# A change to a kernel

A Trainium2 kernel in raw Bass. Each change is traced through the code before it is run; then its result is given, and at the end why.

## The inputs

From the reference program:

~~~python
kernel_name = 'mk_xattn_ffn_d1_seqx_r8_17efa5'
~~~

The reference program's inputs, by name, type and shape:

~~~text
x: float32 [32, 64, 512]
ctx_4096: float32 [32, 64, 512]
L0_xattn_Wq: float32 [64, 64]
L0_xattn_bq: float32 [64]
L0_xattn_Wk: float32 [64, 64]
L0_xattn_bk: float32 [64]
L0_xattn_Wv: float32 [64, 64]
L0_xattn_bv: float32 [64]
L0_xattn_Wo: float32 [64, 64]
L0_xattn_bo: float32 [64]
L0_ffn_qweight: int32 [64, 512]
L0_ffn_qzeros: int32 [4, 64]
L0_ffn_scales: float16 [4, 512]
L0_ffn_g_idx: int32 [512]
L0_ffn_bias: float16 [512]
~~~

## The kernel

This version passes the check below. Parts that the changes do not touch are left out, as marked.

~~~python
from contextlib import ExitStack
import concourse.bass as bass
from concourse import mybir
F32 = mybir.dt.float32
BF16 = mybir.dt.bfloat16
F16 = mybir.dt.float16
I32 = mybir.dt.int32
ALU = mybir.AluOpType
ACT = mybir.ActivationFunctionType
AX = mybir.AxisListType
P = 128
B, C, T = 32, 64, 512
H, WIN = 8, 16
HD = C // H
HH = H // 2
PAIRS = 2
NB = 2 * PAIRS
STEPS = B // NB
QB = 16
KB = 32
NU = T // QB
LEFT = WIN // 2
TP = (NU - 1) * QB + KB
OCT = 8
NQ = NU // 4
SLOTS = 8
GROUPS, IN_F, OUT_F = 4, 512, 512
NIB = 8
KC = IN_F // P
EPS = 1e-5
MASKED = -1e30
SUM_LAG, NORM_LAG = 1, 2
TURN_LAG, REST_LAG, VALUE_LAG = 4, 5, 6
S_BANKS = 3
LEVELS = 5
LAST_ON_BANK = {0: 6, 1: 7, 2: 5}
class Step:
    def __init__(self, i, k):
        self.i, self.k = i, k
        self.par = k % 2
    def after(self, per, event=0):
        return self.i * (2 * per) + (self.k * per + event + 1)
    def before(self, per):
        return self.i * (2 * per) + self.k * per
    def shift(self, d):
        return Step(self.i, self.k + d)
def run_steps(eng, step):
    step(Step(0, 0), False, False, True, True)
    step(Step(0, 1), False, True, True, True)
    with eng.Fori(0, (STEPS - 4) // 2) as i:
        step(Step(i, 2), True, True, True, True)
        step(Step(i, 3), True, True, True, True)
    step(Step(0, STEPS - 2), True, True, True, True)
    step(Step(0, STEPS - 1), True, True, True, False)
    step(Step(0, STEPS), True, True, False, False)
    step(Step(0, STEPS + 1), True, False, False, False)
def lagged(s, lag, cur, done, at):
    if s >= lag:
        return [(at, s - lag)] if cur else []
    return [(at.shift(-1), s - lag + SLOTS)] if done else []
def build(nc, x, ctx_in, wq, bq, wk, bk, wv, bv, wo, bo, qweight, qzeros, scales, g_idx, bias, out):
# ... lines 62 to 64 left out
    with ExitStack() as es:
        def sb(name, shape, dt=F32):
            return es.enter_context(nc.sbuf_tensor(name, shape, dt))
        def ps(name):
            return es.enter_context(nc.psum_tensor(name, [P, 512], F32))
        def sem(name):
            return es.enter_context(nc.semaphore(name))
        x_sb = sb("x_sb", [P, PAIRS, T])
        c_sb = sb("c_sb", [P, PAIRS, T])
# ... lines 74 to 76 left out
        xn = sb("xn", [P, PAIRS, T])
        q32 = sb("q32", [P, T])
        k32 = sb("k32", [P, T])
        q_parts = sb("q_parts", [P, 2, PAIRS, T], F16)
        k_parts = [sb(f"k_parts{i}", [P, 2, PAIRS, TP], F16) for i in range(2)]
        q_diag = [sb(f"q_diag{i}", [P, 2 * PAIRS * NU, H, QB], F16) for i in range(2)]
        v32 = sb("v32", [P, 2, TP])
        vt32 = sb("vt32", [P, 2 * NU * KB])
        v_parts = sb("v_parts", [P, 2, 2 * NU * KB], F16)
        v_diag = sb("v_diag", [P, 2 * 2, NU, HH, NB, HD], F16)
        row_max = sb("row_max", [P, S_BANKS, 16], BF16)
        probs = sb("probs", [P, NU // OCT, OCT, NB, KB])
# ... lines 89 to 91 left out
        pt = sb("pt", [P, 2, 2, 4, P], F16)
        att = sb("att", [P, NQ, 2, 64])
        xr_sb = sb("xr_sb", [P, PAIRS, T])
        x1 = sb("x1", [P, PAIRS, T])
        stats2 = sb("stats2", [P, PAIRS, 6])
        mean_var2 = sb("mean_var2", [P, PAIRS, 2])
        rstd2 = sb("rstd2", [P, PAIRS])
# ... lines 99 to 104 stand in the diff
        ff16 = sb("ff16", [P, PAIRS, T], F16)
        ffb = sb("ffb", [P, T], F16)
        wq_t = sb("wq_t", [P, P])
        wk_t = sb("wk_t", [P, P])
        wv_t = sb("wv_t", [P, P])
        wo_t = sb("wo_t", [P, 4, P])
        bq_sb = sb("bq_sb", [P, 1])
        bk_sb = sb("bk_sb", [P, 1])
        bv_sb = sb("bv_sb", [P, 2])
        bo_sb = sb("bo_sb", [P, 1])
        bias_sb = sb("bias_sb", [P, OUT_F], F16)
        ident = sb("ident", [P, P])
        ident16 = sb("ident16", [P, P], F16)
        minus_ident = sb("minus_ident", [P, P], BF16)
        row_pick = sb("row_pick", [P, P], BF16)
        window = sb("window", [P, 16, KB], BF16)
# ... lines 121 to 164 stand in the diff
        xr_in = sem("xr_in")
        stored = [sem(f"stored{i}") for i in range(PAIRS)]
        half_ready = sem("half_ready")
        x_stats = sem("x_stats")
        x_var = sem("x_var")
        x_rstd = sem("x_rstd")
        x1_stats = sem("x1_stats")
# ... lines 172 to 200 left out
        x1_ready = sem("x1_ready")
        x2_ready = sem("x2_ready")
        x2_main = sem("x2_main")
        x2_rest = sem("x2_rest")
        ft_done = sem("ft_done")
        ft_out = sem("ft_out")
        ff_done = sem("ff_done")
# ... lines 208 to 214 stand in the diff
            return view[bass.ds(at.i * 2 + at.k, 1), :, :, :].rearrange("n p q t -> (n p) q t")
        def bank_of_probs(k):
            return probs[:, k // 2, :, k % 2:NB:2, :]
        def half_of_blocks(tile, part):
            n = NU // 2 * KB
            return tile.rearrange("p (f c) -> p f c", f=2)[:, :, part * n:(part + 1) * n]
        def of_head(q, h):
            rows = slice(h * NB * HD, (h + 1) * NB * HD)
            return (att[rows, q, :, :].rearrange("p f (u t) -> p (f u) t", t=QB),
                    ps_o[rows, :].rearrange("p (a h t) -> p a h t", h=HH, t=QB)[:, :, h, :])
# ... lines 225 to 238 stand in the diff
            def store(at):
# ... lines 240 to 277 stand in the diff
                    load(Step(i, k))
                    load_residual(Step(i, k - 2))
                    store(Step(i, k - 3))
            load(Step(0, STEPS - 1))
            load_residual(Step(0, STEPS - 3))
            store(Step(0, STEPS - 4))
            load_residual(Step(0, STEPS - 2))
            store(Step(0, STEPS - 3))
            load_residual(Step(0, STEPS - 1))
            store(Step(0, STEPS - 2))
            store(Step(0, STEPS - 1))
            for pr in range(PAIRS):
# ... lines 290 to 301 stand in the diff
            def root(at, mv, var_done, rs, rs_done):
                pool.wait_ge(var_done, at.after(2, 1))
                pool.tensor_tensor(rs[:, :], mv[:, :, 1], eps[:, :], ALU.add).then_inc(rs_done, 1)
                pool.wait_ge(rs_done, at.after(2, 0))
                pool.tensor_tensor(rs[:, :], rs[:, :], minus_half[:, :], ALU.pow).then_inc(rs_done, 1)
            def rest_of_q(at, pr):
                pool.wait_ge(q_out, at.after(2, pr))
                if pr == 0:
                    pool.wait_ge(q_diag_ready, at.before(2))
                pool.tensor_tensor(q_parts[:, 1, pr, :], q32[:, :], q_parts[:, 0, pr, :],
                                   ALU.subtract).then_inc(q_rest, 1)
            def rest_of_k(at, pr):
                pool.wait_ge(k_out, at.after(2, pr))
                real = slice(LEFT, LEFT + T)
                pool.tensor_tensor(k_parts[at.par][:, 1, pr, real], k32[:, :],
                                   k_parts[at.par][:, 0, pr, real], ALU.subtract).then_inc(k_rest, 1)
            def rest_of_v(at, part):
                pool.wait_ge(v_main, at.after(2, part))
                pool.tensor_tensor(half_of_blocks(v_parts[:, 1, :], part), half_of_blocks(vt32[:, :], part),
                                   half_of_blocks(v_parts[:, 0, :], part), ALU.subtract).then_inc(v_rest, 1)
            def sum_rows(at, k):
                pool.wait_ge(exped, at.after(8, k))
                src, width, lo = bank_of_probs(k), KB // 2, 0
                for level in range(LEVELS):
# ... lines 326 to 328 left out
                    if level == LEVELS - 1:
                        if at.k > 0 or k >= 2:
                            pool.wait_ge(inverted, at.before(8) + k - 1)
                        dst = row_sum[:, k % 2, :].unsqueeze(2)
# ... lines 333 to 337 left out
                    pool.tensor_tensor(dst, a, b, ALU.add).then_inc(summing, 1)
                    lo += width
                    width //= 2
            def normalise(at, k):
# ... lines 342 to 344 left out
                pool.tensor_tensor(src, src, inv.unsqueeze(3).broadcast_to([P, OCT, PAIRS, KB]),
                                   ALU.mult).then_inc(normed, 1)
            def step(at, done2, done, cur, nxt):
                for s in range(SLOTS):
                    if nxt and s == 1:
                        root(at.shift(1), mean_var, x_var, rstd, x_rstd)
                    for st, k in lagged(s, SUM_LAG, cur, done, at):
                        sum_rows(st, k)
                    for st, k in lagged(s, NORM_LAG, cur, done, at):
                        normalise(st, k)
                    if done and s == 7:
                        root(at.shift(-1), mean_var2, x1_var, rstd2, x1_rstd)
                    if cur and s in (0, 6):
# ... lines 358 to 360 left out
                    if nxt and s in (4, 5):
                        rest_of_k(at.shift(1), s - 4)
            root(Step(0, 0), mean_var, x_var, rstd, x_rstd)
            for pr in range(PAIRS):
                rest_of_q(Step(0, 0), pr)
                rest_of_k(Step(0, 0), pr)
# ... lines 367 to 373 stand in the diff
                    act.wait_ge(q_rest, at.before(2) + pr)
                if at.k > 0 and pr == 0:
                    act.wait_ge(q_diag_ready, at.before(2))
                act.activation(q32[:, :], ps_m[0][:, :], ACT.Identity, bias=bq_sb[:, 0:1])
                act.activation(q_parts[:, 0, pr, :], ps_m[0][:, :], ACT.Identity,
                               bias=bq_sb[:, 0:1]).then_inc(q_out, 1)
            def k_taken_out(at, pr):
# ... lines 381 to 383 left out
                act.activation(k32[:, :], ps_m[1][:, :], ACT.Identity, bias=bk_sb[:, 0:1])
                act.activation(k_parts[at.par][:, 0, pr, LEFT:LEFT + T], ps_m[1][:, :], ACT.Identity,
                               bias=bk_sb[:, 0:1]).then_inc(k_out, 1)
            def v_half_out(at, half):
                act.wait_ge(v_done, at.after(2, half))
                act.wait_ge(vt_ready, at.before(2))
                act.activation(v32[:, half, LEFT:LEFT + T], ps_m[half][:, :], ACT.Identity,
                               bias=bv_sb[:, half:half + 1]).then_inc(v_out, 1)
            def main_of_v(at, part):
# ... lines 393 to 396 left out
                act.activation(half_of_blocks(v_parts[:, 0, :], part), half_of_blocks(vt32[:, :], part),
                               ACT.Copy).then_inc(v_main, 1)
            def exp_bank(at, k):
# ... lines 400 to 402 left out
                act.activation(bank_of_probs(k),
                               ps_s[k % S_BANKS][:, :].rearrange("p (u q w) -> p u q w", q=PAIRS, w=KB),
                               ACT.Exp, scale=float(HD) ** -0.5).then_inc(exped, 1)
            def main_of_probs(at, q):
# ... lines 407 to 409 left out
                act.activation(pt[:, q % 2, 0, :, :],
                               ps_t[q % 2][:, :].rearrange("p (u c) -> p u c", c=P), ACT.Copy).then_inc(p_main, 1)
            def take_out(at, q):
# ... lines 413 to 415 left out
                for h in range(HH):
                    op = act.activation(*of_head(q, h), ACT.Copy)
                op.then_inc(att_ready, 1)
            def main_of_x2(at, pr):
# ... lines 420 to 422 left out
                act.activation(x2_parts[:, pr, 0, :], x2[:, pr, :], ACT.Copy).then_inc(x2_main, 1)
            def x2_turned_out(at, pr):
# ... lines 425 to 427 left out
                act.activation(x2t[:, pr, :], ps_m[pr][:, :].bitcast(F16), ACT.Copy).then_inc(ft_out, 1)
            def ffn_out(at, pr):
# ... lines 430 to 432 left out
                act.activation(ff16[:, pr, :], ps_m[pr][:, :], ACT.Copy).then_inc(ff_out, 1)
            def step(at, done2, done, cur, nxt):
                for s in range(SLOTS):
# ... lines 436 to 438 left out
                    if cur and s in (0, 2):
# ... lines 440 to 451 left out
                    if cur:
                        exp_bank(at, s)
                    for st, q in lagged(s, TURN_LAG, cur, done, at):
                        main_of_probs(st, q)
                    for st, q in lagged(s, VALUE_LAG, cur, done, at):
                        take_out(st, q)
            for pr in range(PAIRS):
                q_taken_out(Step(0, 0), pr)
# ... lines 460 to 529 stand in the diff
                dve.wait_ge(stats_done, at.after(2, 1))
                dve.memset(gate[:, :], 0.0)
                for pr in range(PAIRS):
                    dve.bn_aggr(mv[:, pr, :], st[:, pr, :]).then_inc(var_done, 1)
            def normed_rows(at, src, dst, mv, rs, ready):
                for pr in range(PAIRS):
                    dve.tensor_scalar(dst[:, pr, :], src[:, pr, :], mv[:, pr, 0:1], rs[:, pr:pr + 1],
                                      ALU.subtract, ALU.mult).then_inc(ready, 1)
# ... lines 538 to 546 left out
            def q_diagonals(at, pr):
# ... lines 548 to 551 left out
                dst = q_diag[at.par][:, :, :, :].rearrange("p (a q u) h t -> p a q u h t", a=2, q=PAIRS)
                for h in range(H):
                    op = dve.tensor_scalar(dst[:, :, pr, :, h, :], src, head_of_row[:, h:h + 1], None, ALU.mult)
                op.then_inc(q_diag_ready, 1)
            def turn_v(at, half):
                dve.wait_ge(v_out, at.after(2, half))
                if half == 0:
                    dve.wait_ge(v_rest, at.before(2))
                keys = v32[:, half, :]
                src = bass.AP(keys.tensor, keys.offset, [keys.ap[0], [QB, NU], [1, KB]])
                dst = vt32[:, half * NU * KB:(half + 1) * NU * KB].rearrange("p (u c) -> p u c", c=KB)
                dve.transpose(dst, src).then_inc(vt_ready, 1)
            def v_diagonals(at, part, batches):
# ... lines 565 to 567 left out
                blocks = slice(part * NU // 2, (part + 1) * NU // 2)
                src = v_parts[:, :, :].rearrange("p a (f u h c) -> p (a f) u h c", f=2, h=HH, c=HD)[:, :, blocks]
                for b in batches:
                    op = dve.tensor_scalar(v_diag[:, :, blocks, :, b, :], src, batch_of_row[:, b:b + 1], None, ALU.mult)
                if batches[-1] == NB - 1:
                    op.then_inc(v_diag_ready, 1)
            def maxima(at, k):
                dve.wait_ge(scored, at.after(8, k))
                dve.tensor_reduce(row_max[:, k % S_BANKS, :],
                                  ps_s[k % S_BANKS][:, :].rearrange("p (c w) -> p c w", w=KB),
# ... lines 578 to 583 left out
            def rest_of_probs(at, q):
                dve.wait_ge(p_main, at.after(8, q))
                dve.tensor_tensor(pt[:, q % 2, 1, :, :], ps_t[q % 2][:, :].rearrange("p (u c) -> p u c", c=P),
                                  pt[:, q % 2, 0, :, :], ALU.subtract).then_inc(p_rest, 1)
            def residual(at, pr):
# ... lines 589 to 592 left out
                dve.scalar_tensor_tensor(x1[:, pr, :], ps_m[pr][:, :], bo_sb[:, 0:1], xr_sb[:, pr, :],
                                         ALU.add, ALU.add).then_inc(x1_ready, 1)
            def moments_x1(at, pr):
                dve.wait_ge(x1_ready, at.after(2, pr))
                statistics(pr, x1, stats2, x1_stats)
                if pr == PAIRS - 1:
                    aggregate(at, stats2, x1_stats, mean_var2, x1_var)
            def norm_x1(at):
                dve.wait_ge(x1_rstd, at.after(2, 1))
                normed_rows(at, x1, x2, mean_var2, rstd2, x2_ready)
            def rest_of_x2(at, pr):
                dve.wait_ge(x2_main, at.after(2, pr))
                dve.wait_ge(x2_ready, at.after(2, pr))
                dve.tensor_tensor(x2_parts[:, pr, 1, :], x2[:, pr, :], x2_parts[:, pr, 0, :],
                                  ALU.subtract).then_inc(x2_rest, 1)
            def outputs(at, pr):
                dve.wait_ge(ff_out, at.after(2, pr))
                dve.wait_ge(out_ready, at.before(2) + pr)
# ... lines 611 to 616 stand in the diff
                        maxima(at, s)
                    for st, q in lagged(s, REST_LAG, cur, done, at):
                        rest_of_probs(st, q)
                    for st, k in lagged(s, SUM_LAG, cur, done, at):
# ... lines 621 to 626 stand in the diff
                    if nxt and s == 1:
                        norm_x(at.shift(1))
                    if done and s in (0, 1):
                        v_diagonals(at.shift(-1), 1, (range(0, 1), range(1, NB))[s])
                    if cur and s in (2, 3):
                        v_diagonals(at, 0, (range(0, 2), range(2, NB))[s - 2])
# ... lines 633 to 635 left out
                        q_diagonals(at.shift(1), s - 4)
                    if done and s in (6, 7):
                        residual(at.shift(-1), s - 6)
                        moments_x1(at.shift(-1), s - 6)
                    if nxt and s in (6, 7):
                        turn_v(at.shift(1), s - 6)
# ... lines 642 to 649 stand in the diff
            turn_v(first, 1)
# ... lines 651 to 673 stand in the diff
                if at.k > 2:
                    pe.wait_ge(ff_out, at.shift(-3).after(2, pr))
            def project_q(at, pr):
                pe.wait_ge(xn_ready, at.after(2, pr))
                if pr == 0:
                    bank_free(at, 0)
                else:
                    pe.wait_ge(q_out, at.after(2, 0))
                pe.matmul(ps_m[0][:, :], wq_t[:, :], xn[:, pr, :], start=True, stop=True).then_inc(q_done, 1)
            def project_k(at, pr):
# ... lines 684 to 688 left out
                pe.matmul(ps_m[1][:, :], wk_t[:, :], c_sb[:, pr, :], start=True, stop=True).then_inc(k_done, 1)
            def project_v(at, half):
                pe.wait_ge(k_out if half else q_out, at.after(2, 1))
                for pr in range(PAIRS):
                    last = pe.matmul(ps_m[half][pr * 64:pr * 64 + 64, :], wv_t[:, half * 64:half * 64 + 64],
                                     c_sb[:, pr, :], start=True, stop=True)
                last.then_inc(v_done, 1)
            def scores(at, k):
                octet, side = k // 2, k % 2
                bank = ps_s[k % S_BANKS]
# ... lines 699 to 705 left out
                rows = slice(side * 64, side * 64 + 64)
                pe.matmul(bank[:, :], row_pick[rows, :],
                          window[rows, :, :].rearrange("p c w -> p (c w)"),
                          start=True, stop=False, skip_group_check=True)
                for u in range(OCT):
                    for pr in range(PAIRS):
                        blk = octet * OCT + u
                        cell = (u * PAIRS + pr) * KB
                        for qp, kp in ((0, 0), (0, 1), (1, 0)):
                            last = pe.matmul(bank[:, cell:cell + KB],
                                             q_diag[at.par][rows, (qp * PAIRS + pr) * NU + blk, :, :]
                                             .rearrange("p h t -> p (h t)"),
                                             k_parts[at.par][rows, kp, pr, blk * QB:blk * QB + KB],
                                             start=False, stop=False, skip_group_check=True)
                last.then_inc(scored, 1)
            def shift_scores(at, k):
                pe.wait_ge(maxed, at.after(8, k))
                pe.matmul(ps_s[k % S_BANKS][:, :].rearrange("p (c w) -> p c w", w=KB), minus_ident[:, :],
                          row_max[:, k % S_BANKS, :].unsqueeze(2).broadcast_to([P, 16, KB]),
                          start=False, stop=True, skip_group_check=True).then_inc(shifted, 1)
            def turn_probs(at, q):
# ... lines 727 to 732 stand in the diff
                                        ident[:, :])
                last.then_inc(turned, 1)
            def values(at, q):
                if q in (0, NQ // 2):
                    pe.wait_ge(v_diag_ready, at.after(2, q // (NQ // 2)))
                pe.wait_ge(p_rest, at.after(8, q))
                if at.k > 0 or q > 0:
                    pe.wait_ge(att_ready, at.before(8) + q)
                for half in range(2):
                    for j in range(4):
                        cell = (half * 4 + j) * 64
                        terms = ((0, 0), (0, 1), (1, 0))
                        for n, (vp, pp) in enumerate(terms):
                            last = pe.matmul(ps_o[:, cell:cell + 64],
                                             v_diag[:, vp * 2 + half, 4 * q + j, :, :, :]
                                             .rearrange("p h b c -> p (h b c)"),
                                             pt[:, q % 2, pp, j, half * 64:half * 64 + 64],
                                             start=n == 0, stop=n == len(terms) - 1)
                last.then_inc(valued, 1)
            def project_out(at, pr, nxt):
# ... lines 753 to 757 left out
                for half in range(2):
                    last = pe.matmul(ps_m[pr][:, :], wo_t[:, 2 * pr + half, :],
                                     att[:, :, half, :], start=half == 0, stop=half == 1)
                last.then_inc(wo_done, 1)
            def turn_x2(at, pr):
                pe.wait_ge(x2_rest, at.after(2, pr))
                for part in range(2):
                    for c in range(KC):
                        n = part * KC + c
                        last = pe.transpose(ps_m[pr][:, :].bitcast(F16)[:, n * P:(n + 1) * P],
                                            x2_parts[:, pr, part, c * P:(c + 1) * P], ident16[:, :])
                last.then_inc(ft_done, 1)
            def feed_forward(at, pr):
                pe.wait_ge(ft_out, at.after(2, pr))
                for n in range(2 * KC):
                    last = pe.matmul(ps_m[pr][:, :], x2t[:, pr, n * P:(n + 1) * P], w_ffn[:, n % KC, :],
                                     start=n == 0, stop=n == 2 * KC - 1)
                last.then_inc(ff_done, 1)
            def step(at, done2, done, cur, nxt):
                for s in range(SLOTS):
                    for st, q in lagged(s, VALUE_LAG, cur, done, at):
                        values(st, q)
                    if cur:
                        shift_scores(at, s)
                    for st, q in lagged(s, TURN_LAG, cur, done, at):
                        turn_probs(st, q)
                    if cur and s < SLOTS - 1:
# ... lines 785 to 790 stand in the diff
                    if done2 and s in (1, 2):
                        feed_forward(at.shift(-2), s - 1)
                    if nxt and s in (2, 3):
                        project_q(at.shift(1), s - 2)
                    if nxt and s in (3, 4):
                        project_k(at.shift(1), s - 3)
                    if nxt and s in (4, 5):
                        project_v(at.shift(1), s - 4)
# ... lines 799 to 812 stand in the diff
def kernel(**inputs):
    import numpy as _np
    import concourse.bacc as _bacc
    from concourse import mybir as _mybir
    from concourse.bass_utils import run_bass_kernel_spmd as _run
    nc = _bacc.Bacc("TRN2", target_bir_lowering=False, num_devices=1)
    arrays, args = {}, []
    for name in _INS:
        a = _np.ascontiguousarray(inputs[name])
        arrays[f"in_{name}"] = a
        args.append(nc.dram_tensor(f"in_{name}", a.shape, _mybir.dt.from_np(a.dtype), kind="ExternalInput").ap())
    result = nc.dram_tensor("result", (B, C, T), F32, kind="ExternalOutput").ap()
# ... lines 825 to 827 left out
~~~

## The check

Each version is built for the chip and then run in the instruction-level simulator with its race detector on. The run must end, and the outputs must be finite and agree with the reference within bounds. A version can fail by a data race, a semaphore race, a deadlock, NaN or inf, wrong values, a read of memory that it has not written, or a refusal by the build. The simulator fills memory that was never written with NaN and refuses most reads of bytes that still belong to an earlier tile. The race detector takes semaphore waits and drains, with what follows from them, as order. Queue order serves between TensorE's matmuls and transposes, except in the row-tile case below; on another engine it does not order a compute instruction's write after an earlier compute instruction's read, whatever the distance. It also counts as data races, when nothing orders them, two engines on one PSUM bank and 32-partition quadrant, reads included; two matmuls from different row tiles of one tiling mode into one bank and quadrant; and two Pool instructions in which different Q7 cores both read or both write the same 16 partitions, the cores being counted from each operand's start partition. A wait on an engine's compute instruction covers its earlier compute instructions. Most reads of SBUF or PSUM bytes last written under another tensor's name are refused, padding included.

## Change 1, to the kernel above

~~~diff
--- before.py
+++ after.py
@@ -99,6 +99,7 @@
         minus_half = sb("minus_half", [P, PAIRS])
         eps = sb("eps", [P, PAIRS])
         gate = sb("gate", [P, 1])
+        shift_i = sb("shift_i", [P, 1], I32)
         x2 = sb("x2", [P, PAIRS, T])
         x2_parts = sb("x2_parts", [P, PAIRS, 2, T], F16)
         x2t = sb("x2t", [P, PAIRS, 2 * KC * P], F16)
@@ -121,44 +122,43 @@
         head_of_row = sb("head_of_row", [P, H])
         batch_of_row = sb("batch_of_row", [P, NB])
         w_ffn = sb("w_ffn", [P, KC, OUT_F], F16)
+        early = att[:, :, :, :].rearrange("p q f t -> p (q f t)")
+        wq_in, wk_in, wv_in = (early[:, n * P:(n + 1) * P] for n in range(3))
+        wo_in = early[:, 3 * P:7 * P].rearrange("p (n c) -> p n c", c=P)
+        w_rows = ff16[:, :, :].rearrange("p q t -> p (q t)").bitcast(F32).rearrange("p (n c) -> p n c", c=C)
         scratch = v_diag[:, :, :, :, :, :].rearrange("p a u h b c -> p (a u h b c)")
-        early = probs[:, :, :, :, :].rearrange("p o u b w -> p (o u b w)")
-        wq_in, wk_in, wv_in = (early[:, n * P:(n + 1) * P] for n in range(3))
-        wo_in = early[:, 4 * P:8 * P].rearrange("p (n c) -> p n c", c=P)
-        def carve(at, n, dt):
-            size = {I32: 2, F32: 2, F16: 1}[dt]
-            return scratch[:, at:at + n * size].bitcast(dt)
-        part_i = carve(0, 4, I32)
-        part_f = carve(8, 4, F32)
-        col_i = carve(16, P, I32)
-        col_f = carve(16 + 256, P, F32)
-        t_i = carve(16 + 512, P, I32)
-        t_f = carve(16 + 768, P, F32)
-        lo_f = carve(16 + 1024, KB, F32)
-        hi_f = carve(16 + 1088, KB, F32)
-        shift_i = carve(16 + 1152, 2, I32)
-        word_i = carve(2048, KC * OUT_F, I32)
-        nib_i = carve(2048 + 4096, KC * OUT_F, I32)
-        z_in = carve(2048 + 8192, OUT_F // NIB, I32)
-        z_i = carve(2048 + 8192 + 128, OUT_F, I32)
-        g_i = carve(2048 + 9216 + 256, IN_F, I32)
-        g_f = carve(2048 + 10240 + 256, IN_F, F32)
-        gneg_f = carve(2048 + 11264 + 256, IN_F, F32)
-        q4_in = q_diag[1][:, :, :, :].rearrange("p a b c -> p (a b c)")
-        nib_f = q4_in[:, 0:2 * KC * OUT_F].bitcast(F32)
-        lev_h = q4_in[:, 4096:4096 + KC * OUT_F]
-        z_h = q4_in[:, 8192:8192 + OUT_F]
-        s_h = q4_in[:, 8704:8704 + OUT_F]
-        hot_h = q4_in[:, 9216:9216 + IN_F]
+        taken = [0]
+        def carve(n, dt):
+            taken[0] += 2 * n
+            return scratch[:, taken[0] - 2 * n:taken[0]].bitcast(dt)
+        part_i, part_f = carve(4, I32), carve(4, F32)
+        col_i, col_f = carve(P, I32), carve(P, F32)
+        t_i, t_f = carve(P, I32), carve(P, F32)
+        lo_f, hi_f = carve(KB, F32), carve(KB, F32)
+        z_in, z_i = carve(OUT_F // NIB, I32), carve(OUT_F, I32)
+        g_i, g_f, gneg_f = carve(IN_F, I32), carve(IN_F, F32), carve(IN_F, F32)
+        words = [(x1, x2)[c // 2][:, c % 2, :].bitcast(I32) for c in range(KC)]
+        nib_f = [xr_sb[:, n, :] for n in range(2)]
+        lev_h, z_h, s_h, hot_h = (x2t[:, n // 2, (n % 2) * 512:(n % 2) * 512 + 512] for n in range(4))
         ps_s = [ps(f"ps_s{i}") for i in range(S_BANKS)]
         ps_t = [ps(f"ps_t{i}") for i in range(2)]
         ps_o = ps("ps_o")
         ps_m = [ps(f"ps_m{i}") for i in range(2)]
-        setup_loaded = sem("setup_loaded")
-        setup_zeroed = sem("setup_zeroed")
+        weights_in = sem("weights_in")
+        biases_in = sem("biases_in")
+        ffn_in = sem("ffn_in")
+        words_in = sem("words_in")
+        zeroed = sem("zeroed")
         iotas = sem("iotas")
+        ident_ready = sem("ident_ready")
         consts = sem("consts")
-        setup_pe = sem("setup_pe")
+        consts_ready = sem("consts_ready")
+        tables = sem("tables")
+        tables_ready = sem("tables_ready")
+        dequant = sem("dequant")
+        spread = sem("spread")
+        laid = sem("laid")
+        w_turned = sem("w_turned")
         wt_copied = sem("wt_copied")
         x_in = sem("x_in")
         c_in = sem("c_in")
@@ -208,7 +208,7 @@
         ff_out = sem("ff_out")
         ffb_ready = sem("ffb_ready")
         out_ready = sem("out_ready")
-        N_LOADS = 2 * (2 + 2 + 4) + 6 + 2 * NB + 1 + KC + 3
+        N_FFN_LOADS = 4
         def x_row(at, view):
             if isinstance(at.i, int):
                 return view[2 * at.i + at.k]
@@ -225,14 +225,18 @@
         block = es.enter_context(nc.Block())
         @block.sync
         def _(sp):
-            def load(at):
+            def load_x(at):
                 if at.k > 0:
                     sp.wait_ge(xn_ready, at.before(2))
                 sp.dma_start(x_sb[:, :, :], x_row(at, x_v)).then_inc(x_in, 16)
+            def load_c(at):
                 if at.k > 0:
                     sp.wait_ge(k_done, at.before(2))
                     sp.wait_ge(v_done, at.before(2))
                 sp.dma_start(c_sb[:, :, :], x_row(at, ctx_v)).then_inc(c_in, 16)
+            def load(at):
+                load_x(at)
+                load_c(at)
             def load_residual(at):
                 sp.wait_ge(x1_ready, at.before(2))
                 sp.dma_start(xr_sb[:, :, :], x_row(at, x_v)).then_inc(xr_in, 16)
@@ -240,38 +244,32 @@
                 for pr in range(PAIRS):
                     sp.wait_ge(out_ready, at.after(2, pr))
                     sp.dma_start(x_row(at, out_v)[:, pr, :], x1[:, pr, :]).then_inc(stored[pr], 16)
-            load(Step(0, 0))
-            sp.wait_ge(setup_zeroed, 4)
-            for b in range(2):
-                r = slice(b * C, (b + 1) * C)
-                sp.dma_start(wq_in[r, r], wq).then_inc(setup_loaded, 16)
-                sp.dma_start(wk_in[r, r], wk).then_inc(setup_loaded, 16)
-                for half in range(2):
-                    rows = slice(half * 64 + b * 32, half * 64 + b * 32 + 32)
-                    sp.dma_start(wv_in[rows, r], wv[half * 32:half * 32 + 32, :]).then_inc(setup_loaded, 16)
-                    for pr in range(PAIRS):
-                        cols = wo_in[r, 2 * pr + half, :].rearrange("p (h b c) -> p h b c", h=HH, b=NB)
-                        sp.dma_start(cols[:, :, 2 * pr + b, :],
-                                     wo[:, half * 32:half * 32 + 32].rearrange("o (h c) -> o h c", c=HD)
-                                     ).then_inc(setup_loaded, 16)
-            for b in range(2):
-                r = slice(b * C, (b + 1) * C)
-                sp.dma_start(bq_sb[r, :], bq.unsqueeze(1)).then_inc(setup_loaded, 16)
-                sp.dma_start(bk_sb[r, :], bk.unsqueeze(1)).then_inc(setup_loaded, 16)
-                sp.dma_start(bo_sb[r, :], bo.unsqueeze(1)).then_inc(setup_loaded, 16)
-            for b in range(NB):
-                for half in range(2):
-                    sp.dma_start(bv_sb[b * 32:b * 32 + 32, half:half + 1],
-                                 bv[half * 32:half * 32 + 32].unsqueeze(1)).then_inc(setup_loaded, 16)
-            sp.dma_start(bias_sb[:, :], bias.unsqueeze(0).broadcast_to([P, OUT_F])).then_inc(setup_loaded, 16)
+            def twice(w):
+                return w.unsqueeze(0).broadcast_to([2, C, w.shape[1]])
+            load_x(Step(0, 0))
+            sp.dma_start(w_rows[:, 0, :], twice(wq)).then_inc(weights_in, 16)
+            sp.dma_start(w_rows[:, 1, :], twice(wk)).then_inc(weights_in, 16)
+            for half in range(2):
+                sp.dma_start(w_rows[half * 64:half * 64 + 64, 2, :],
+                             wv[half * 32:half * 32 + 32, :].unsqueeze(0).broadcast_to([2, 32, C])
+                             ).then_inc(weights_in, 16)
+            sp.dma_start(w_rows[:, 3, :], twice(wo)).then_inc(weights_in, 16)
+            load_c(Step(0, 0))
+            for tile, vector in ((bq_sb, bq), (bk_sb, bk), (bo_sb, bo)):
+                sp.dma_start(tile[:, :], twice(vector.unsqueeze(1))).then_inc(biases_in, 16)
+            for half in range(2):
+                sp.dma_start(bv_sb[:, half:half + 1], bv[half * 32:half * 32 + 32].unsqueeze(1).unsqueeze(0)
+                             .broadcast_to([NB, 32, 1])).then_inc(biases_in, 16)
+            sp.dma_start(z_in[0:GROUPS, :], qzeros).then_inc(ffn_in, 16)
+            sp.dma_start(s_h[0:GROUPS, :], scales).then_inc(ffn_in, 16)
+            sp.dma_start(g_i[0:GROUPS, :], g_idx.unsqueeze(0).broadcast_to([GROUPS, IN_F])).then_inc(ffn_in, 16)
+            sp.dma_start(bias_sb[:, :], bias.unsqueeze(0).broadcast_to([P, OUT_F])).then_inc(ffn_in, 16)
             for c in range(KC):
-                words = qweight[c * 16:(c + 1) * 16, :].unsqueeze(1).broadcast_to([16, NIB, OUT_F])
-                sp.dma_start(word_i[:, c * OUT_F:(c + 1) * OUT_F], words).then_inc(setup_loaded, 16)
-            sp.dma_start(z_in[0:GROUPS, :], qzeros).then_inc(setup_loaded, 16)
-            sp.dma_start(s_h[0:GROUPS, :], scales).then_inc(setup_loaded, 16)
-            sp.dma_start(g_i[0:GROUPS, :], g_idx.unsqueeze(0).broadcast_to([GROUPS, IN_F])).then_inc(setup_loaded, 16)
+                rows = qweight[c * 16:(c + 1) * 16, :].unsqueeze(1).broadcast_to([16, NIB, OUT_F])
+                sp.dma_start(words[c], rows).then_inc(words_in, 16)
             load(Step(0, 1))
             load(Step(0, 2))
+            sp.wait_ge(dequant, 5 * KC)
             load_residual(Step(0, 0))
             with sp.Fori(0, (STEPS - 4) // 2) as i:
                 for k in (3, 4):
@@ -290,12 +288,10 @@
                 sp.wait_ge(stored[pr], 16 * STEPS)
         @block.gpsimd
         def _(pool):
-            for tile in (wq_in, wk_in, wv_in):
-                pool.memset(tile[:, :], 0.0).then_inc(setup_zeroed, 1)
-            pool.memset(wo_in[:, :, :], 0.0).then_inc(setup_zeroed, 1)
             pool.iota(part_i[:, 0:1], pattern=[[0, 1]], base=0, channel_multiplier=1).then_inc(iotas, 1)
             pool.iota(col_i[:, :], pattern=[[1, P]], base=0, channel_multiplier=0).then_inc(iotas, 1)
             pool.iota(t_i[:, :], pattern=[[0, H], [1, QB]], base=0, channel_multiplier=0).then_inc(iotas, 1)
+            pool.memset(early[:, :], 0.0).then_inc(zeroed, 1)
             pool.memset(minus_half[:, :], -0.5).then_inc(half_ready, 1)
             pool.memset(eps[:, :], EPS).then_inc(half_ready, 1)
             pool.wait_ge(half_ready, 2)
@@ -367,7 +363,30 @@
             run_steps(pool, step)
         @block.scalar
         def _(act):
-            act.wait_ge(setup_loaded, 16 * N_LOADS)
+            def lay_out(tile, n, rows, b):
+                return act.activation(tile[rows, b * C:(b + 1) * C], w_rows[rows, n, :], ACT.Copy)
+            act.wait_ge(weights_in, 16 * 5)
+            act.wait_ge(zeroed, 1)
+            for n, tile in enumerate((wq_in, wk_in)):
+                for b in range(2):
+                    op = lay_out(tile, n, slice(b * C, (b + 1) * C), b)
+                op.then_inc(laid, 1)
+            for half in range(2):
+                for b in range(2):
+                    op = lay_out(wv_in, 2, slice(half * 64 + b * 32, half * 64 + b * 32 + 32), b)
+            op.then_inc(laid, 1)
+            for n, tile in enumerate((wq_t, wk_t, wv_t)):
+                act.wait_ge(w_turned, n + 1)
+                act.activation(tile[:, :], ps_t[0][:, n * P:(n + 1) * P], ACT.Copy).then_inc(wt_copied, 1)
+            for b in range(2):
+                rows = slice(b * C, (b + 1) * C)
+                for pr in range(PAIRS):
+                    cols = wo_in[rows, 2 * pr:2 * pr + 2, :].rearrange("p f (h b c) -> p f h b c", b=NB, c=HD)
+                    op = act.activation(cols[:, :, :, 2 * pr + b, :],
+                                        w_rows[rows, 3, :].rearrange("p (f h c) -> p f h c", f=2, c=HD),
+                                        ACT.Copy)
+            op.then_inc(laid, 1)
+            act.wait_ge(biases_in, 16 * 5)
             def q_taken_out(at, pr):
                 act.wait_ge(q_done, at.after(2, pr))
                 if not (at.k == 0 and pr == 0):
@@ -460,70 +479,17 @@
                 k_taken_out(Step(0, 0), pr)
             v_half_out(Step(0, 0), 0)
             v_half_out(Step(0, 0), 1)
+            act.wait_ge(w_turned, 4)
+            act.activation(wo_t[:, :, :], ps_t[1][:, :].rearrange("p (n c) -> p n c", c=P),
+                           ACT.Copy).then_inc(wt_copied, 1)
             run_steps(act, step)
         @block.vector
         def _(dve):
-            done = [0]
-            def in_order(instruction):
-                done[0] += 1
-                instruction.then_inc(consts, 1)
-                dve.wait_ge(consts, done[0])
-            for par in range(2):
-                in_order(dve.memset(k_parts[par][:, :, :, :], 0.0))
-            in_order(dve.memset(v32[:, :, :], 0.0))
-            dve.wait_ge(iotas, 3)
-            in_order(dve.tensor_scalar(part_i[:, 1:2], part_i[:, 0:1], 63, None, ALU.bitwise_and))
-            in_order(dve.tensor_scalar(part_i[:, 2:3], part_i[:, 1:2], 3, None, ALU.logical_shift_right))
-            in_order(dve.tensor_scalar(part_i[:, 3:4], part_i[:, 0:1], 5, None, ALU.logical_shift_right))
-            in_order(dve.tensor_scalar(shift_i[:, 0:1], part_i[:, 0:1], 7, 2, ALU.bitwise_and,
-                                       ALU.logical_shift_left))
-            in_order(dve.tensor_scalar(shift_i[:, 1:2], part_i[:, 0:1], 31, 3, ALU.bitwise_and,
-                                       ALU.logical_shift_right))
-            in_order(dve.tensor_copy(part_f[:, :], part_i[:, :]))
-            in_order(dve.tensor_copy(col_f[:, :], col_i[:, :]))
-            in_order(dve.tensor_copy(t_f[:, :], t_i[:, :]))
-            in_order(dve.tensor_scalar(ident[:, :], col_f[:, :], part_f[:, 0:1], None, ALU.is_equal))
-            in_order(dve.tensor_scalar(minus_ident[:, :], ident[:, :], -1.0, None, ALU.mult))
-            in_order(dve.tensor_copy(ident16[:, :], ident[:, :]))
-            in_order(dve.tensor_scalar(row_pick[:, :], t_f[:, :], part_f[:, 1:2], None, ALU.is_equal))
-            in_order(dve.tensor_scalar(head_of_row[:, :], col_f[:, 0:H], part_f[:, 2:3], None, ALU.is_equal))
-            in_order(dve.tensor_scalar(batch_of_row[:, :], col_f[:, 0:NB], part_f[:, 3:4], None, ALU.is_equal))
-            in_order(dve.tensor_scalar(t_f[:, 0:KB], col_f[:, 0:KB], part_f[:, 1:2], None, ALU.subtract))
-            in_order(dve.tensor_scalar(lo_f[:, :], t_f[:, 0:KB], 0.0, MASKED, ALU.is_lt, ALU.mult))
-            in_order(dve.tensor_scalar(hi_f[:, :], t_f[:, 0:KB], float(WIN - 1), MASKED, ALU.is_gt, ALU.mult))
-            in_order(dve.tensor_tensor(lo_f[:, :], lo_f[:, :], hi_f[:, :], ALU.add))
-            in_order(dve.tensor_copy(window[:, :, :], lo_f[:, :].unsqueeze(1).broadcast_to([P, 16, KB])))
-            dve.wait_ge(setup_loaded, 16 * N_LOADS)
-            in_order(dve.tensor_copy(part_f[:, 0:1], part_i[:, 0:1]))
-            zi = z_i[0:GROUPS, :].rearrange("g (w j) -> g w j", j=NIB)
-            for j in range(NIB):
-                in_order(dve.tensor_scalar(zi[:, :, j], z_in[0:GROUPS, :], 4 * j, 15,
-                                           ALU.logical_shift_right, ALU.bitwise_and))
-            in_order(dve.tensor_copy(z_h[0:GROUPS, :], z_i[0:GROUPS, :]))
-            g, neg = g_f[0:GROUPS, :], gneg_f[0:GROUPS, :]
-            in_order(dve.tensor_copy(g, g_i[0:GROUPS, :]))
-            in_order(dve.tensor_scalar(neg, g, 0.0, float(GROUPS), ALU.is_lt, ALU.mult))
-            in_order(dve.tensor_tensor(g, g, neg, ALU.add))
-            in_order(dve.tensor_scalar(g, g, 0.0, float(GROUPS - 1), ALU.max, ALU.min))
-            in_order(dve.tensor_scalar(hot_h[0:GROUPS, :], g, part_f[0:GROUPS, 0:1], None, ALU.is_equal))
-            hot_at = done[0]
-            in_order(dve.tensor_tensor(nib_i[:, :], word_i[:, :],
-                                       shift_i[:, 0:1].broadcast_to([P, KC * OUT_F]),
-                                       ALU.logical_shift_right))
-            in_order(dve.tensor_scalar(nib_i[:, :], nib_i[:, :], 15, None, ALU.bitwise_and))
-            in_order(dve.tensor_copy(nib_f[:, :], nib_i[:, :]))
-            for c in range(KC):
-                cols = slice(c * OUT_F, (c + 1) * OUT_F)
-                dve.wait_ge(setup_pe, 2 * c + 1)
-                in_order(dve.tensor_tensor(lev_h[:, cols], nib_f[:, cols], ps_t[0][:, :], ALU.subtract))
-                dve.wait_ge(setup_pe, 2 * c + 2)
-                in_order(dve.tensor_tensor(w_ffn[:, c, :], lev_h[:, cols], ps_t[1][:, :], ALU.mult))
-            dve.wait_ge(setup_pe, 2 * KC + 1)
-            for n, tile in enumerate((wq_t, wk_t, wv_t)):
-                dve.tensor_copy(tile[:, :], ps_m[0][:, n * P:(n + 1) * P]).then_inc(wt_copied, 1)
-            dve.wait_ge(setup_pe, 2 * KC + 2)
-            dve.tensor_copy(wo_t[:, :, :], ps_m[1][:, :].rearrange("p (n c) -> p n c", c=P)).then_inc(wt_copied, 1)
-            assert hot_at == HOT_AT, hot_at
+            counts = {}
+            def in_order(signal, instruction):
+                counts[signal.name] = counts.get(signal.name, 0) + 1
+                instruction.then_inc(signal, 1)
+                dve.wait_ge(signal, counts[signal.name])
             def statistics(pr, src, st, stats_done):
                 dve.bn_stats(st[:, pr, :], src[:, pr, :]).then_inc(stats_done, 1)
             def aggregate(at, st, stats_done, mv, var_done):
@@ -611,6 +577,16 @@
                 dve.tensor_tensor(ffb[:, :], ff16[:, pr, :], bias_sb[:, :], ALU.add).then_inc(ffb_ready, 1)
                 dve.wait_ge(ffb_ready, at.after(2, pr))
                 dve.tensor_tensor(x1[:, pr, :], x1[:, pr, :], ffb[:, :], ALU.add).then_inc(out_ready, 1)
+            def dequantise(c):
+                in_order(dequant, dve.tensor_tensor(words[c], words[c],
+                                                    shift_i[:, 0:1].broadcast_to([P, OUT_F]),
+                                                    ALU.logical_shift_right))
+                in_order(dequant, dve.tensor_scalar(words[c], words[c], 15, None, ALU.bitwise_and))
+                in_order(dequant, dve.tensor_copy(nib_f[c % 2], words[c]))
+                dve.wait_ge(spread, 2 * c + 1)
+                in_order(dequant, dve.tensor_tensor(lev_h, nib_f[c % 2], ps_t[0][:, :], ALU.subtract))
+                dve.wait_ge(spread, 2 * c + 2)
+                in_order(dequant, dve.tensor_tensor(w_ffn[:, c, :], lev_h, ps_t[1][:, :], ALU.mult))
             def step(at, done2, done, cur, nxt):
                 for s in range(SLOTS):
                     if cur:
@@ -621,6 +597,8 @@
                         invert(st, k)
                     if nxt and s == 0:
                         moments_x(at.shift(1))
+                    if cur and not done and s < KC:
+                        dequantise(s)
                     if done2 and s == 0:
                         rest_of_x2(at.shift(-2), 0)
                         rest_of_x2(at.shift(-2), 1)
@@ -642,8 +620,55 @@
                     if done and s == 7:
                         norm_x1(at.shift(-1))
             first = Step(0, 0)
+            dve.wait_ge(iotas, 3)
+            in_order(consts, dve.tensor_scalar(part_i[:, 1:2], part_i[:, 0:1], 63, None, ALU.bitwise_and))
+            in_order(consts, dve.tensor_scalar(part_i[:, 2:3], part_i[:, 1:2], 3, None,
+                                               ALU.logical_shift_right))
+            in_order(consts, dve.tensor_scalar(part_i[:, 3:4], part_i[:, 0:1], 5, None,
+                                               ALU.logical_shift_right))
+            in_order(consts, dve.tensor_copy(part_f[:, :], part_i[:, :]))
+            in_order(consts, dve.tensor_copy(col_f[:, :], col_i[:, :]))
+            in_order(ident_ready, dve.tensor_scalar(ident[:, :], col_f[:, :], part_f[:, 0:1], None,
+                                                    ALU.is_equal))
             moments_x(first)
+            in_order(consts, dve.tensor_scalar(head_of_row[:, :], col_f[:, 0:H], part_f[:, 2:3], None,
+                                               ALU.is_equal))
+            in_order(consts, dve.tensor_scalar(batch_of_row[:, :], col_f[:, 0:NB], part_f[:, 3:4], None,
+                                               ALU.is_equal))
+            in_order(consts, dve.tensor_copy(t_f[:, :], t_i[:, :]))
+            in_order(consts, dve.tensor_scalar(row_pick[:, :], t_f[:, :], part_f[:, 1:2], None, ALU.is_equal))
             norm_x(first)
+            in_order(consts, dve.tensor_scalar(minus_ident[:, :], ident[:, :], -1.0, None, ALU.mult))
+            in_order(consts, dve.tensor_copy(ident16[:, :], ident[:, :]))
+            in_order(consts, dve.tensor_scalar(t_f[:, 0:KB], col_f[:, 0:KB], part_f[:, 1:2], None,
+                                               ALU.subtract))
+            in_order(consts, dve.tensor_scalar(lo_f[:, :], t_f[:, 0:KB], 0.0, MASKED, ALU.is_lt, ALU.mult))
+            in_order(consts, dve.tensor_scalar(hi_f[:, :], t_f[:, 0:KB], float(WIN - 1), MASKED, ALU.is_gt,
+                                               ALU.mult))
+            in_order(consts, dve.tensor_tensor(lo_f[:, :], lo_f[:, :], hi_f[:, :], ALU.add))
+            in_order(consts, dve.tensor_copy(window[:, :, :],
+                                             lo_f[:, :].unsqueeze(1).broadcast_to([P, 16, KB])))
+            for edge in (slice(0, LEFT), slice(LEFT + T, TP)):
+                in_order(consts, dve.memset(v32[:, :, edge], 0.0))
+                for par in range(2):
+                    in_order(consts, dve.memset(k_parts[par][:, :, :, edge], 0.0))
+            in_order(consts_ready, dve.tensor_scalar(shift_i[:, :], part_i[:, 0:1], 7, 2, ALU.bitwise_and,
+                                                     ALU.logical_shift_left))
+            dve.wait_ge(ffn_in, 16 * N_FFN_LOADS)
+            zi = z_i[0:GROUPS, :].rearrange("g (w j) -> g w j", j=NIB)
+            for j in range(NIB):
+                in_order(tables, dve.tensor_scalar(zi[:, :, j], z_in[0:GROUPS, :], 4 * j, 15,
+                                                   ALU.logical_shift_right, ALU.bitwise_and))
+            in_order(tables, dve.tensor_copy(z_h[0:GROUPS, :], z_i[0:GROUPS, :]))
+            g, neg = g_f[0:GROUPS, :], gneg_f[0:GROUPS, :]
+            in_order(tables, dve.tensor_copy(g, g_i[0:GROUPS, :]))
+            in_order(tables, dve.tensor_scalar(neg, g, 0.0, float(GROUPS), ALU.is_lt, ALU.mult))
+            in_order(tables, dve.tensor_tensor(g, g, neg, ALU.add))
+            in_order(tables, dve.tensor_scalar(g, g, 0.0, float(GROUPS - 1), ALU.max, ALU.min))
+            in_order(tables_ready, dve.tensor_scalar(hot_h[0:GROUPS, :], g, part_f[0:GROUPS, 0:1], None,
+                                                     ALU.is_equal))
+            dve.wait_ge(biases_in, 16 * 5)
+            dve.wait_ge(words_in, 16 * KC)
             q_diagonals(first, 0)
             q_diagonals(first, 1)
             turn_v(first, 0)
@@ -651,23 +676,24 @@
             run_steps(dve, step)
         @block.tensor
         def _(pe):
-            pe.wait_ge(consts, HOT_AT)
-            for c in range(KC):
+            def turn_weight(bank, n, tile):
+                return pe.transpose(bank[:, n * P:(n + 1) * P], tile, ident[:, :])
+            pe.wait_ge(ident_ready, 1)
+            for n, tile in enumerate((wq_in, wk_in, wv_in)):
+                pe.wait_ge(laid, n + 1)
+                turn_weight(ps_t[0], n, tile).then_inc(w_turned, 1)
+            def spread_groups(c):
                 hot = hot_h[0:GROUPS, c * P:(c + 1) * P]
-                if c:
-                    pe.wait_ge(consts, HOT_AT + 3 + 2 * (c - 1) + 1)
-                pe.matmul(ps_t[0][:, :], hot, z_h[0:GROUPS, :], start=True, stop=True).then_inc(setup_pe, 1)
-                if c:
-                    pe.wait_ge(consts, HOT_AT + 3 + 2 * (c - 1) + 2)
-                pe.matmul(ps_t[1][:, :], hot, s_h[0:GROUPS, :], start=True, stop=True).then_inc(setup_pe, 1)
-            pe.wait_ge(setup_loaded, 16 * N_LOADS)
-            for n, tile in enumerate((wq_in, wk_in, wv_in)):
-                last = pe.transpose(ps_m[0][:, n * P:(n + 1) * P], tile[:, :], ident[:, :])
-            last.then_inc(setup_pe, 1)
-            for n in range(4):
-                last = pe.transpose(ps_m[1][:, n * P:(n + 1) * P], wo_in[:, n, :], ident[:, :])
-            last.then_inc(setup_pe, 1)
-            pe.wait_ge(wt_copied, 4)
+                if c == 0:
+                    pe.wait_ge(tables_ready, 1)
+                else:
+                    pe.wait_ge(dequant, 5 * c - 1)
+                pe.matmul(ps_t[0][:, :], hot, z_h[0:GROUPS, :], start=True, stop=True).then_inc(spread, 1)
+                if c == 0:
+                    pe.wait_ge(wt_copied, 4)
+                else:
+                    pe.wait_ge(dequant, 5 * c)
+                pe.matmul(ps_t[1][:, :], hot, s_h[0:GROUPS, :], start=True, stop=True).then_inc(spread, 1)
             def bank_free(at, pr):
                 if at.k > 0:
                     pe.wait_ge(v_out, at.shift(-1).after(2, pr))
@@ -727,6 +753,8 @@
                 pe.wait_ge(normed, at.after(8, 2 * (q // 2) + 1))
                 if at.k > 0 or q >= 2:
                     pe.wait_ge(p_rest, at.before(8) + q - 1)
+                else:
+                    pe.wait_ge(dequant, 5 * KC)
                 for j in range(4):
                     last = pe.transpose(ps_t[q % 2][:, j * P:(j + 1) * P],
                                         probs[:, q // 2, 4 * (q % 2) + j, :, :].rearrange("p b w -> p (b w)"),
@@ -785,6 +813,8 @@
                         scores(at, s + 1)
                     if nxt and s == SLOTS - 1:
                         scores(at.shift(1), 0)
+                    if cur and not done and s < KC:
+                        spread_groups(s)
                     if done2 and s == 0:
                         turn_x2(at.shift(-2), 0)
                         turn_x2(at.shift(-2), 1)
@@ -799,14 +829,19 @@
                     if done and s in (5, 6):
                         project_out(at.shift(-1), s - 5, nxt)
             first = Step(0, 0)
+            pe.wait_ge(wt_copied, 3)
             for pr in range(PAIRS):
                 project_q(first, pr)
                 project_k(first, pr)
             project_v(first, 0)
             project_v(first, 1)
+            pe.wait_ge(laid, 4)
+            for n in range(4):
+                last = turn_weight(ps_t[1], n, wo_in[:, n, :])
+            last.then_inc(w_turned, 1)
+            pe.wait_ge(consts_ready, 1)
             scores(first, 0)
             run_steps(pe, step)
-HOT_AT = 3 + 19 + 1 + NIB + 1 + 5
 _INS = ['x', 'ctx_4096', 'L0_xattn_Wq', 'L0_xattn_bq', 'L0_xattn_Wk', 'L0_xattn_bk', 'L0_xattn_Wv', 'L0_xattn_bv',
         'L0_xattn_Wo', 'L0_xattn_bo', 'L0_ffn_qweight', 'L0_ffn_qzeros', 'L0_ffn_scales', 'L0_ffn_g_idx',
         'L0_ffn_bias']
~~~

### Trace

1. Hunks in order.
- `shift_i` becomes its own [P,1] I32 tensor.
- Aliases: `early` in `att`; `w_rows` in `ff16`; scratch re-carved in `v_diag`; `words` in `x1`/`x2`; `nib_f` in `xr_sb`; `lev_h, z_h, s_h, hot_h` in `x2t`; new semaphores.
- `N_FFN_LOADS = 4`.
- `load` split into `load_x` and `load_c`.
- SP set-up DMAs use broadcast sources; `dequant` wait before `load_residual`.
- Pool zeroes `early`.
- ACT lays out the weights and copies `wq_t, wk_t, wv_t` from `ps_t[0]`.
- ACT copies `wo_t` from `ps_t[1]`; the DVE set-up block goes.
- `dequantise(c)` added, called in step 0 for s < 4.
- DVE constants interleaved with the first step.
- PE: `turn_weight`, `spread_groups`, a `dequant` wait in `turn_probs`, new prologue waits; `HOT_AT` goes.

2. Shapes. `att` holds 8·2·64 = 1024 F32; `wo_in` ends at 7·128 = 896. `ff16` is 1024 F16 = 512 F32 = 8 rows of 64; rows 0 to 3 are used. Carving uses 2·(8+512+64+64+512+1536) = 5392 F16 of 32768. `x2t` is [P,2,1024]: `lev_h` = [0, 0:512], `z_h` = [0, 512:1024], `s_h` = [1, 0:512], `hot_h` = [1, 512:1024], all disjoint. All aliases are views of the tensor they live in, so the names match. `part_i` has all four columns written before `tensor_copy(part_f, part_i)`.

3. DMA counts. `weights_in` gets wq, wk, two wv halves and wo: 5, and ACT waits `16 * 5`. `biases_in` 3+2 = 5, `ffn_in` 4, `words_in` 4. Every wait is for the full total, so partial sums cannot meet it. The wv load puts `wv[half*32+j]` on partition half·64+b·32+j, as the old DMA did; `lay_out` moves it to columns b·64. For wo, the column split `(f h c)` with f=2 gives half·32+h·8+c into `wo_in[rows, 2pr+f]` slot `2*pr+b`, the old layout. ACT partition starts are 0, 32, 64, 96.

4. Do PE and ACT meet on `ps_t[0]` in the prologue? The Trainium skill, page "PSUM — Partial Sum Buffer", states that two engines on one bank and quadrant collide even at disjoint columns. PE runs:
- `wait laid 1`, transpose to columns 0:128, `w_turned`=1
- `wait laid 2`, columns 128:256, `w_turned`=2
- `wait laid 3`, columns 256:384, `w_turned`=3

ACT raises `laid` 1, 2, 3 in its lay-out loops, then runs `act.wait_ge(w_turned, n + 1)` and copies `ps_t[0][:, n*P:(n+1)*P]`.

5. Copy n=0 waits only for `w_turned >= 1`, so it follows transpose 0. Transpose 1 waits for `laid >= 2`, raised by an ACT instruction that precedes copy 0; it has no wait on `wt_copied`. Transpose 2 waits for `laid >= 3`, likewise raised before copy 0. The first PE wait on `wt_copied` is `pe.wait_ge(wt_copied, 3)`, which comes after all three transposes in PE program order. In the other direction, copy 0 does not wait for `w_turned` 2 or 3. `ps("ps_t0")` is [P,512] F32, one bank, and both accesses cover all 128 partitions. So ACT's read for n=0 and PE's writes for n=1 and n=2 share bank and quadrants with no order either way; copy 1 and transpose 2 form a further pair. The old code raised `setup_pe` once, after the last of the three transposes, and DVE waited for `2 * KC + 1` before any copy; that single wait is gone. The check counts this pairing as a data race, whatever the timing.

6. Could anything fail before step 5? `pool.memset(early)` is waited by `act.wait_ge(zeroed, 1)` before ACT writes over it. The three iotas write separate carved ranges, and DVE waits `iotas` 3. `ident` reaches PE through `ident_ready`. `w_rows` reads follow `weights_in`. The broadcast DMAs name each destination element once, and a source may repeat. None of these precedes step 5 as a fault. The body of `moments_x` is left out.

7. `ps_t[1]` and wo. PE waits `laid 4`, writes four transposes, and raises `w_turned` to 4 on the last; ACT waits `w_turned 4` before its read. `spread_groups(0)` waits `wt_copied 4` before writing `ps_t[1]`; its write to `ps_t[0]` follows the earlier `wt_copied 3` wait. This pair is ordered.

8. `spread` and `dequant` by hand. c=0: PE waits `tables_ready`, `spread`=1, then 2. DVE counts 1 to 3 for unpacking, 4 reads `ps_t[0]` after `spread` 1, 5 reads `ps_t[1]` after `spread` 2. c=1: PE waits `dequant` 4 before rewriting `ps_t[0]` and 5 before `ps_t[1]`. c=3: waits 14 and 15; DVE ends at 20. `turn_probs` for q<2 at step 0 waits 20 = `5 * KC` before writing `ps_t`. `cur and not done` holds only for `Step(0, 0)`. `in_order` serialises the rewrites of `lev_h` and `nib_f`.

9. Is there a cycle? At slot s, PE issues `shift_scores(s)`, `scores(s+1)`, then `spread_groups(s)`; DVE issues `maxima(s)`, then `dequantise(s)`. `spread_groups(s)` needs DVE's slot s−1 work, which precedes it. ACT's `wo_t` copy sits before `run_steps` and needs PE's `project_v` and `laid 4`, both earlier. SP waits `dequant` 20 after `load(Step(0, 2))`, whose waits need step-1 projections at slots 2 to 5 of step 0; those do not depend on `load_residual`. The waits in `scores` and `exp_bank` are left out. No cycle shows.

10. Later reuse of aliased bytes. `xr_sb`: SP waits `dequant` 20 before the DMA. `x1`/`x2`: DVE rewrites them after its own `in_order` waits. `v_diag` scratch: `v_diagonals` at s=2 follows all `tables` waits, and `shift_i` now lives outside it. `att`: `take_out` at s=6 follows ACT's `w_turned 4` wait, which covers the PE reads of `early`. `x2t`: ACT writes at step 2, after chains through PE's later instructions. `ff16`: `ffn_out` follows waits reached through `laid 4`.

11. Edge memsets. `k_parts` edges are read by `scores` after `pe.wait_ge(consts_ready, 1)`, which follows the memsets. They are disjoint from ACT's writes to `LEFT:LEFT+T`, and TP = 31·16+32 = 528 = 8+512+8, so every column is covered. `v32` edges are read by `turn_v` on DVE after `in_order`. `x1_ready` reading `bo_sb` follows `dve.wait_ge(biases_in, 80)`.

12. Weighing. The counts, layouts and aliases close. The pair in step 5, ACT's read of `ps_t[0][:, 0:128]` against PE's transposes into columns 128:384 of the same bank, lacks any ordering on every schedule and arises in the first instructions of the run. The forecast is a data race reported as a PSUM bank conflict on `ps_t[0]`.

Verdict before the run: it fails with a data race (chance of passing: 4 in 100).

### Result

The version failed with a data race.

~~~text
PsumBankConflict: PSUM bank conflict (core 0): Activation READ(ps_t0) and the earlier PE WRITE(ps_t0) both use PSUM bank 3, partitions 0-31, and nothing orders them: the earlier instruction is PE instruction #2 and engine Activation is only synchronized with PE instructions through #1.
Prior Instruction I-3111 :  PE Matmult wait:S[laid]>=2 out=[dt.float32@ps_t0_set+128:[[512, 128], [1, 128]]] in=[dt.float32@ident_set:[[128, 128], [1, 128]], dt.float32@att_set+128:[[1024, 128], [1, 128]]] start_tensor_calc=True stop_tensor_calc=True is_transpose=True tile_size=(128, 128) tile_position=(0, 0)  update:S[w_turned]++1
Current Instruction I-1158 : ACT Activation wait:S[w_turned]>=1 out=[dt.float32@wq_t_set:[[128, 128], [1, 128]]] in=[dt.float32@ps_t0_set:[[512, 128], [1, 128]], 0, 1, 0] func=ActivationFunctionType.Copy  update:S[wt_copied]++1
~~~

## Trying a fix

Step 5 found it: PE instruction #2 is the transpose with wait laid>=2 into `ps_t[0]` columns 128:256, while `act.wait_ge(w_turned, n + 1)` synchronizes copy 0, writing `wq_t`, only through #1. ACT must wait for all three transposes before its first read.

~~~diff
--- before.py
+++ after.py
@@ -376,6 +376,6 @@
                     op = lay_out(wv_in, 2, slice(half * 64 + b * 32, half * 64 + b * 32 + 32), b)
             op.then_inc(laid, 1)
+            act.wait_ge(w_turned, 3)
             for n, tile in enumerate((wq_t, wk_t, wv_t)):
-                act.wait_ge(w_turned, n + 1)
                 act.activation(tile[:, :], ps_t[0][:, n * P:(n + 1) * P], ACT.Copy).then_inc(wt_copied, 1)
             for b in range(2):
~~~

ACT raises `laid` to 3 before the new wait, so PE can finish all three transposes without a cycle. The fourth `w_turned` increment follows `wt_copied` 3 and goes with writes to `ps_t[1]`. Every copy then follows every transpose in `ps_t[0]`, and `spread_groups(0)` still follows the copies. The main remaining risk is a second fault in the left-out waits or in the reused tensors that the early stop hid. Chance of passing: 84 in 100.

The patched version passed the check.

The run confirms that one wait for all three transposes cures the fault and that no second fault shows in the simulator; the patched version was not run on a chip. The split prologue stays. What is given up is the overlap of the first copies with the later transposes. Giving each transpose a bank of its own, for example one of the three `ps_s` tensors, idle until `scores(first, 0)`, would be another place to mend.

## Why change 1 failed

Two engines' accesses to one PSUM bank and quadrant need an order between them, even at disjoint columns. The rule comes from the check, and the skill page that step 4 names agrees. Before the change, a single increment, `last.then_inc(setup_pe, 1)` after the last transpose, protected the corresponding lines, which then used `ps_m[0]`: DVE awaited it before any copy. A chip would be harmed whenever the two accesses overlap in time: that page reports status 1004 and mostly wrong data for colliding readers (not run).

The trace in hindsight. Step 5 decided it. The further pairs with the third transpose were not reported, since the run stopped first; the repair orders them too. One number in step 2 is false: `v_diag` is [P, 2 * 2, NU, HH, NB, HD] = 4·32·4·4·8 = 16384 F16 elements per partition, not 32768 (that is its size in bytes). The 5392 carved elements still fit, so the step's conclusion stands. Steps 6 and 9 rested partly on left-out lines (`moments_x`, the waits in `scores` and `exp_bank`), and step 10 asserted the `x2t` and `ff16` chains without quoting waits. The patched version leaves those lines unchanged and passed, which settles the deadlock and alias doubts for the simulator only. The trace named no second fault.

To carry over. When a change replaces one wait after a group of TensorE writes into a PSUM bank with a wait per piece, check whether the reader of one piece shares bank and quadrant with the write of any later piece. Disjoint columns do not separate them; an order between the two, separate banks or separate quadrants do.
